# A change to a kernel

A Trainium2 kernel in raw Bass. Each change is traced through the code before it is run; then its result is given, and at the end why.

## The inputs

From the reference program:

~~~python
kernel_name = 'mk_adj_preln_d2_adj_r2_b6a19b'
~~~

The reference program's inputs, by name, type and shape:

~~~text
x: float32 [64, 128, 384]
adj: float32 [64, 128, 128]
L0_gnn_Wq: float32 [384, 384]
L0_gnn_Wk: float32 [384, 384]
L0_gnn_Wv: float32 [384, 384]
L0_gnn_bv: float32 [384]
L0_gnn_Wo: float32 [384, 384]
L0_gnn_bo: float32 [384]
L1_gnn_W_left: float32 [2, 384, 384]
L1_gnn_W_right: float32 [2, 384, 384]
L1_gnn_W_lin: float32 [2, 384, 384]
L1_gnn_b_lin: float32 [2, 384]
L1_gnn_ln_a: float32 [2, 384]
L1_gnn_ln_b: float32 [2, 384]
~~~

## The kernel

This version passes the check below. Parts that the changes do not touch are left out, as marked.

~~~python
from contextlib import ExitStack
import concourse.bass as bass
from concourse import mybir
ALU = mybir.AluOpType
ACT = mybir.ActivationFunctionType
F32 = mybir.dt.float32
F32R = mybir.dt.float32r
F16 = mybir.dt.float16
P = 128
H = 384
C = H // P
G = 2
T = G * P
NH = 12
D = H // NH
HC = P // D
DA = D + 1
HL = H + 2
L = 2
HI, LO = 0, 1
LN_EPS = 1e-5
GNN_EPS = 1e-3
SUM_EPS = 1e-10
Q_SCALE = H ** -0.5 / 2 * 8
K_SCALE = 1 / 8
TEMPER = H ** 0.5
WQ, WK, WV, WO = range(4)
def w_left(l):
    return 4 + 3 * l
def w_right(l):
    return 5 + 3 * l
def w_lin(l):
    return 6 + 3 * l
NW = 4 + 3 * L
BANK = {
# ... lines 36 to 38 left out
    3: ["N10", "S03", "S12", "QK1", "HTa"],
    4: ["HL10", "S02", "S11", "PV0", "PV1", "HTb"],
    5: ["N11", "S01", "N02", "HL01", "OT0", "OT1"],
    6: ["T2b", "AT", "C10", "N00", "T1b", "C00"],
    7: ["U1", "N01", "S13", "C01", "V0"],
}
ORDER = {
# ... lines 46 to 48 left out
    "PE": [
        ("WO1", 0), ("N10", -1), ("N11", -1), ("N12", -1), ("HL10", -1), ("T2b", 0), ("T2a", 0), ("U1", -1), ("S02", 1),
        ("S00", 1), ("S01", 1), ("S03", 1), ("HL11", -1), ("AT", 0), ("N01", 0), ("S10", 1), ("C11", -1), ("C10", -1),
        ("N02", 0), ("T1a", 2), ("N00", 0), ("S12", 1), ("S11", 1), ("HL00", 0), ("S13", 1), ("HL01", 0), ("T1b", 2), ("U0", 0),
        ("PV0", 1), ("QK0", 2), ("QK1", 2), ("C00", 0), ("C01", 0), ("QK2", 2), ("OT0", 1), ("V0", 2), ("PV1", 1), ("WO0", 1),
        ("OT1", 1), ("HTb", 0), ("HTa", 0), ("V1", 2)],
    "ACT": [
# ... lines 56 to 61 left out
    "DVE": [
# ... lines 63 to 67 left out
        ("S10", 1), ("S12", 1), ("HL00", 0), ("T1b", 2), ("U0.m", 0), ("y0", -1), ("U0.w", 0), ("pl10", 1), ("U0.d", 0),
        ("y1", -1), ("U0.dh", 0), ("PV0.r", 1), ("U0.dl", 0), ("HL01", 0), ("PV0.n", 1), ("pl11", 1), ("PV0.o", 1), ("C00", 0),
        ("C01", 0), ("gst00", 0), ("gst01", 0), ("gag0", 0), ("QK1", 2), ("QK0", 2), ("OT0", 1), ("r01", 1), ("PV1.r", 1),
        ("PV1.n", 1), ("PV1.o", 1), ("WO0", 1), ("OT1", 1)],
# ... lines 72 to 75 left out
HEAD = {
# ... lines 77 to 83 left out
    "PE": [
        ("S01", 0), ("T1a", 0), ("T1b", 0), ("S02", 0), ("QK1", 0), ("QK0", 0), ("QK2", 0), ("V0", 0), ("S00", 0), ("S03", 0),
        ("V1", 0), ("S11", 0), ("T1b", 1), ("S12", 0), ("S10", 0), ("S13", 0), ("T1a", 1), ("AT", 0), ("QK0", 1), ("PV0", 0),
        ("QK1", 1), ("QK2", 1), ("V0", 1), ("OT0", 0), ("PV1", 0), ("WO0", 0), ("OT1", 0), ("V1", 1), ("WO1", 0), ("S02", 1),
        ("S00", 1), ("S01", 1), ("S03", 1), ("T2b", 0), ("T2a", 0), ("N02", 0), ("N01", 0), ("N00", 0), ("S12", 1), ("S10", 1),
        ("S11", 1), ("T1a", 2), ("HL00", 0), ("S13", 1), ("T1b", 2), ("U0", 0), ("QK0", 2), ("PV0", 1), ("HL01", 0), ("QK1", 2),
        ("C00", 0), ("C01", 0), ("QK2", 2), ("OT0", 1), ("PV1", 1), ("V0", 2), ("WO0", 1), ("OT1", 1), ("HTb", 0), ("HTa", 0),
        ("V1", 2), ("WO1", 1), ("N10", 0), ("N11", 0), ("N12", 0), ("T2a", 1), ("HL10", 0), ("S01", 2), ("U1", 0), ("S00", 2),
        ("S02", 2), ("T2b", 1), ("S03", 2), ("HL11", 0), ("AT", 1), ("N01", 1), ("C10", 0), ("C11", 0), ("N02", 1), ("N00", 1),
        ("S11", 2), ("T1a", 3), ("S12", 2), ("S10", 2), ("HL00", 1), ("S13", 2), ("HL01", 1), ("T1b", 3), ("U0", 1), ("PV0", 2),
        ("QK0", 3), ("QK1", 3), ("C01", 1), ("C00", 1), ("QK2", 3), ("OT0", 2), ("V0", 3), ("PV1", 2), ("WO0", 2), ("OT1", 2),
        ("HTb", 1), ("HTa", 1), ("V1", 3)],
# ... lines 96 to 110 left out
    "DVE": [
        ("ln1_st", 0), ("ln1_ag", 0), ("ln1_st", 1), ("ln1_ag", 1), ("w0", 0), ("w1", 0), ("T1a", 0), ("T1b", 0), ("w2", 0),
        ("w3", 0), ("w4", 0), ("w5", 0), ("QK1", 0), ("QK0", 0), ("QK2", 0), ("w6", 0), ("va0", 0), ("S03", 0), ("S02", 0),
        ("S01", 0), ("w7", 0), ("S00", 0), ("pl01", 0), ("va1", 0), ("S13", 0), ("T1b", 1), ("pl00", 0), ("T1a", 1), ("S10", 0),
        ("S12", 0), ("S11", 0), ("V0", 0), ("V1", 0), ("r00", 0), ("pl11", 0), ("PV0.r", 0), ("PV0.n", 0), ("PV0.o", 0),
        ("const", 0), ("pl10", 0), ("w8", 0), ("w9", 0), ("r01", 0), ("va0", 1), ("QK0", 1), ("OT0", 0), ("PV1.r", 0),
        ("PV1.n", 0), ("PV1.o", 0), ("WO0", 0), ("V0", 1), ("OT1", 0), ("QK2", 1), ("QK1", 1), ("va1", 1), ("WO1", 0),
        ("ln2_st", 0), ("ln2_ag", 0), ("S02", 1), ("S01", 1), ("S03", 1), ("ln1_st", 2), ("S00", 1), ("r00", 1), ("T2b", 0),
        ("T2a", 0), ("ln1_ag", 2), ("pl01", 1), ("V1", 1), ("pl00", 1), ("N02", 0), ("N01", 0), ("N00", 0), ("T1a", 2),
        ("S10", 1), ("T1b", 2), ("S11", 1), ("S12", 1), ("U0.m", 0), ("U0.w", 0), ("S13", 1), ("pl10", 1), ("HL00", 0),
        ("PV0.r", 1), ("U0.d", 0), ("U0.dh", 0), ("pl11", 1), ("U0.dl", 0), ("HL01", 0), ("PV0.n", 1), ("PV0.o", 1), ("C00", 0),
        ("C01", 0), ("gst00", 0), ("gst01", 0), ("gag0", 0), ("QK0", 2), ("OT0", 1), ("QK2", 2), ("r01", 1), ("PV1.r", 1),
        ("PV1.n", 1), ("PV1.o", 1), ("QK1", 2), ("WO0", 1), ("va0", 2), ("OT1", 1), ("HTb.h", 0), ("HTb.l", 0), ("HTa.h", 0),
# ... lines 124 to 127 left out
        ("S10", 2), ("S12", 2), ("S11", 2), ("S13", 2), ("HL00", 1), ("T1b", 3), ("HL01", 1), ("U0.m", 1), ("y0", 0),
        ("U0.w", 1), ("pl10", 2), ("r00", 2), ("U0.d", 1), ("PV0.r", 2), ("U0.dh", 1), ("U0.dl", 1), ("PV0.n", 2), ("y1", 0),
        ("pl11", 2), ("PV0.o", 2), ("C01", 1), ("C00", 1), ("gst01", 1), ("gst00", 1), ("gag0", 1), ("QK0", 3), ("QK1", 3),
        ("r01", 2), ("OT0", 2), ("PV1.r", 2), ("PV1.n", 2), ("PV1.o", 2), ("WO0", 2), ("OT1", 2)],
    "POOL": [
# ... lines 133 to 136 left out
TAIL = {
# ... lines 138 to 141 left out
    "PE": [
        ("WO1", -3), ("N10", -4), ("N11", -4), ("N12", -4), ("T2a", -3), ("HL10", -4), ("U1", -4), ("S02", -2), ("S01", -2),
        ("S00", -2), ("T2b", -3), ("S03", -2), ("HL11", -4), ("AT", -3), ("N01", -3), ("C10", -4), ("C11", -4), ("N02", -3),
        ("S11", -2), ("N00", -3), ("S10", -2), ("T1a", -1), ("S12", -2), ("HL00", -3), ("S13", -2), ("HL01", -3), ("T1b", -1),
        ("U0", -3), ("PV0", -2), ("QK0", -1), ("QK1", -1), ("C01", -3), ("C00", -3), ("OT0", -2), ("QK2", -1), ("V0", -1),
        ("PV1", -2), ("WO0", -2), ("OT1", -2), ("HTb", -3), ("HTa", -3), ("V1", -1), ("WO1", -2), ("N10", -3), ("N11", -3),
        ("N12", -3), ("HL10", -3), ("T2a", -2), ("T2b", -2), ("U1", -3), ("S01", -1), ("S02", -1), ("S00", -1), ("S03", -1),
        ("HL11", -3), ("AT", -2), ("N01", -2), ("C11", -3), ("C10", -3), ("N02", -2), ("S11", -1), ("S10", -1), ("N00", -2),
        ("S12", -1), ("S13", -1), ("HL00", -2), ("U0", -2), ("HL01", -2), ("PV0", -1), ("C01", -2), ("C00", -2), ("OT0", -1),
        ("PV1", -1), ("WO0", -1), ("OT1", -1), ("HTb", -2), ("HTa", -2), ("WO1", -1), ("N10", -2), ("N11", -2), ("N12", -2),
        ("HL10", -2), ("T2a", -1), ("U1", -2), ("T2b", -1), ("HL11", -2), ("AT", -1), ("N01", -1), ("C10", -2), ("C11", -2),
# ... lines 153 to 169 left out
    "DVE": [
# ... lines 171 to 175 left out
        ("S10", -2), ("S13", -2), ("S11", -2), ("S12", -2), ("HL01", -3), ("T1b", -1), ("r00", -2), ("HL00", -3), ("U0.m", -3),
        ("y0", -4), ("U0.w", -3), ("pl10", -2), ("PV0.r", -2), ("U0.d", -3), ("PV0.n", -2), ("U0.dh", -3), ("PV0.o", -2),
        ("U0.dl", -3), ("y1", -4), ("pl11", -2), ("C01", -3), ("C00", -3), ("r01", -2), ("gst01", -3), ("gst00", -3),
        ("gag0", -3), ("OT0", -2), ("QK1", -1), ("QK0", -1), ("PV1.r", -2), ("PV1.n", -2), ("PV1.o", -2), ("WO0", -2),
# ... lines 180 to 184 left out
        ("S12", -1), ("S13", -1), ("U0.m", -2), ("HL00", -2), ("U0.w", -2), ("pl10", -1), ("U0.d", -2), ("y1", -3),
        ("U0.dh", -2), ("HL01", -2), ("PV0.r", -1), ("U0.dl", -2), ("PV0.n", -1), ("pl11", -1), ("y0", -3), ("C01", -2),
        ("C00", -2), ("gst01", -2), ("gst00", -2), ("PV0.o", -1), ("gag0", -2), ("V1", -1), ("OT0", -1), ("r01", -1),
        ("PV1.r", -1), ("PV1.n", -1), ("PV1.o", -1), ("WO0", -1), ("OT1", -1), ("HTb.h", -2), ("HTb.l", -2), ("HTa.h", -2),
        ("HTa.l", -2), ("WO1", -1), ("ln2_st", -1), ("ln2_ag", -1), ("N10", -2), ("N11", -2), ("N12", -2), ("T2a", -1),
# ... lines 190 to 202 left out
FIRST, LAST = 2, 3
SPLIT_JOBS = (["T1a", "T1b", "QK0", "QK1", "QK2",
              "OT0", "OT1", "T2a", "T2b"] + [f"N{l}{k}" for l in range(L) for k in range(3)] +
              [f"HL{l}{j}" for l in range(L) for j in range(G)])
CONST_LOADS = 5 + 2 * C
def build(nc, x_d, adj_d, w_d, bias_d, bo_d, lna_d, lnb_d, out_d):
    NG = x_d.shape[0] // G
    assert x_d.shape[1] == P and x_d.shape[2] == H and NG % 2 == 0
    def program(engine):
        rounds = [(step, first + ahead) for first in range(FIRST, NG - LAST) for step, ahead in ORDER[engine]]
        return HEAD[engine] + rounds + [(step, NG + back) for step, back in TAIL[engine]]
    def turns(engine, steps):
        return {at: n + 1 for n, at in enumerate(x for x in program(engine) if x[0] in steps)}
# ... lines 216 to 220 left out
    with ExitStack() as ctx:
        def sb(name, shape, dt=F32):
            return ctx.enter_context(nc.sbuf_tensor(name, shape, dt))
        def sem(name):
            return ctx.enter_context(nc.semaphore(name))
        banks = {b: ctx.enter_context(nc.psum_tensor(f"bank{b}", [P, 512], F32)) for b in BANK}
        s_full = {b: sem(f"full{b}") for b in BANK}
        s_free = {b: sem(f"free{b}") for b in BANK}
        s_hi = sem("hi")
        W = sb("weights", [P, NW, 2, C, H], F32R)
        ident = sb("ident", [P, P])
        bv_all = sb("bv_all", [P, H])
        bl_all = sb("bl_all", [P, L, H])
        bo_all = sb("bo_all", [P, H])
        lna_all = sb("lna_all", [P, H])
        lnb_all = sb("lnb_all", [P, H])
        lna_col = sb("lna_col", [P, C])
        lnb_col = sb("lnb_col", [P, C])
        x_sb = sb("x_sb", [P, 2, G, H])
        adj_sb = sb("adj_sb", [P, 2, G, P])
        hA = sb("hA", [P, 2, C, T], F32R)
        qk = sb("qk", [P, 2, 2, 2 * C, T], F16)
        xn1 = sb("xn1", [P, G, H])
        v_sum = sb("v_sum", [P, G, H])
        v2 = sb("v2", [P, 2, G, NH, DA], F16)
        prob = sb("prob", [P, NH, P])
        pp = sb("prob_parts", [P, 2, NH, P], F16)
        pT = sb("pT", [P, 2, NH, P], F16)
        o_sb = sb("o_sb", [P, G, H])
        oT = sb("oT", [P, 2, C, P], F32R)
        x1 = sb("x1", [P, 2, G, H])
        rmin = sb("rmin", [P, G, NH])
        row0 = sb("row0", [P, G, NH])
        rinv = sb("rinv", [P, G, NH])
        h0 = sb("h0", [P, 2, C, T], F32R)
        h1 = sb("h1", [P, 2, C, T], F32R)
        n2 = sb("n2", [P, 2, 2, C, T], F32R)
        hl = sb("hl", [P, 2, G, HL], F32R)
        work = sb("work", [P, C * T])
        tu = work[:, 0:2 * T].rearrange("p (g s i) -> p g s i", g=G, s=2)
        wu = work[:, 2 * T:3 * T].rearrange("p (g i) -> p g i", g=G)
        hx = work[:, :].rearrange("p (c t) -> p c t", c=C)
        dT = sb("dT", [P, 2, G, P], F32R)
        c_sb = sb("c_sb", [P, G, H])
        mask = sb("mask", [P, G, 2, P])
        adjT = sb("adjT", [P, G, P])
        norms = ("ln1", "ln2", "gnn")
        stats = {k: sb(f"stats_{k}", [P, G, 6]) for k in norms}
        mv = {k: sb(f"mv_{k}", [P, G, 2]) for k in norms}
        spread = {k: sb(f"spread_{k}", [P, G]) for k in norms}
        less_mean = {k: sb(f"less_mean_{k}", [P, G]) for k in norms}
        scale = {k: sb(f"scale_{k}", [P, G]) for k in norms}
        shift = {k: sb(f"shift_{k}", [P, G]) for k in norms}
        minus_half = sb("minus_half", [P, G])
        half = sb("half", [P, G])
        minus_one = sb("minus_one", [P, G])
        row_sums = sb("row_sums", [P, 2, G])
        sums, dsum = row_sums[:, 0, :], row_sums[:, 1, :]
        carrier = sb("carrier", [P, 4 + G * HC])
        s_wload = [sem(f"weight_in{i}") for i in range(5)]
        s_setup, s_carrier = sem("setup"), sem("carrier")
        s_whi, s_wlo, s_const, s_cload, s_bvload, s_gconst = (sem(n) for n in ("w_hi", "w_lo", "consts", "const_load", "value_bias_load", "gp_consts"))
        s_vhi, s_vlo = ([sem(f"value_{n}{j}") for j in range(G)] for n in ("hi", "lo"))
        s_xin = [sem("x_in0"), sem("x_in1")]
        s_adjin = [sem("adj_in0"), sem("adj_in1")]
        s_ln = {k: sem(f"scale_shift_{k}") for k in ("ln1", "ln2")}
        s_xn1 = [sem(f"xn1_{j}") for j in range(G)]
        s_xn2 = [sem(f"xn2_{j}") for j in range(G)]
        s_xbo = [sem(f"x_plus_bo{j}") for j in range(G)]
        s_exp = [[sem(f"exps{j}{a}") for a in range(HC)] for j in range(G)]
        s_part = [[sem(f"prob_{n}{b}") for b in range(2)] for n in ("hi", "lo")]
        s_turned = [[sem(f"prob_turned_{n}{b}") for b in range(2)] for n in ("hi", "lo")]
        s_stats = {k: sem(f"stats_{k}") for k in ("ln1", "ln2")}
        s_aggr = {k: sem(f"aggr_{k}") for k in ("ln1", "ln2")}
        s_row0 = [sem(f"row0_{j}") for j in range(G)]
        s_recip = [sem(f"sum_inverse{j}") for j in range(G)]
        s_rinv = [sem(f"negated_inverse{j}") for j in range(G)]
        s_mask = [sem("mask_left"), sem("mask_right")]
        s_w, s_e, s_d, s_dhi, s_dlo = ([sem(f"{n}{l}") for l in range(L)] for n in ("u_sum", "exp_u", "delta", "delta_hi", "delta_lo"))
        s_gst = [[sem(f"gnn_stats{l}{j}") for j in range(G)] for l in range(L)]
        s_gag = [sem(f"gnn_aggr{l}") for l in range(L)]
        s_gn = [sem(f"gnn_scale{l}") for l in range(L)]
        s_z = [sem(f"normed{j}") for j in range(G)]
        s_z0 = [sem(f"normed_first{j}") for j in range(G)]
        s_dsum = [[sem(f"delta_sum{l}{j}") for j in range(G)] for l in range(L)]
        s_h1hi = {ab: sem(f"h1_hi_{ab}") for ab in "ab"}
        s_h1lo = {ab: sem(f"h1_lo_{ab}") for ab in "ab"}
        s_za, s_zb, s_y = ([sem(f"{n}{j}") for j in range(G)] for n in ("scaled", "shifted", "result"))
        s_out = [sem("out0"), sem("out1")]
        s_chain = {k: sem(f"pool_chain_{k}") for k in ("ln1", "ln2", "gnn0", "gnn1")}
        ones_zeros = work[:, 3 * P:3 * P + 4 * G].rearrange("p (s g k) -> p s g k", s=2, g=G)
        LOADS = ((0, 2), (1, 3), (2, 1), (3, 0), (4, 2), (5, 3), (6, 1), (7, 0), (8, 4), (9, 0))
        STAGE_OF = dict(LOADS)
        def staged(m):
            flat = (x1[:, :, :, :].rearrange("p k g h -> p (k g h)")[:, 0:C * H],
                    pT[:, :, :, :].rearrange("p s h q -> p (s h q)").bitcast(F32)[:, 0:C * H],
                    prob[:, :, :].rearrange("p h q -> p (h q)")[:, 0:C * H],
                    pp[:, :, :, :].rearrange("p s h q -> p (s h q)").bitcast(F32)[:, 0:C * H],
                    qk[:, 1, :, :, :].rearrange("p s c t -> p (s c t)").bitcast(F32)[:, 0:C * H])[STAGE_OF[m]]
            return flat.rearrange("p (c o) -> p c o", c=C)
        def wait_load(eng, m):
            eng.wait_ge(s_wload[STAGE_OF[m]], 16 * len([k for k in range(m + 1) if STAGE_OF[k] == STAGE_OF[m]]))
        def ge(eng, s, value):
            if value <= 0:
                return
            eng.wait_ge(s, value)
        def bank(job):
            return banks[bank_of[job]]
        def full(job):
            return s_full[bank_of[job]]
        def free(job):
            return s_free[bank_of[job]]
        def wait_filled(eng, job, g):
            if g >= 0:
                eng.wait_ge(full(job), fill_turn[job, g])
        def wait_drained(eng, job, g):
            if g >= 0:
                eng.wait_ge(free(job), fill_turn[job, g])
        def wait_bank(eng, job, g):
            ge(eng, free(job), fill_turn[job, g] - 1)
        def wait_hi(eng, job, g):
            eng.wait_ge(s_hi, hi_turn[job, g])
        PARTS = [(HI, HI), (HI, LO), (LO, HI)]
        block = ctx.enter_context(nc.Block())
        @block.sync
        def _(sp):
            def run(step, g):
                p, n = g % 2, g // 2
                if step[0] == "w":
                    m = int(step[1])
                    before = [k for k in range(m) if STAGE_OF[k] == STAGE_OF[m]]
                    if before:
                        sp.wait_ge(s_wlo, before[-1] + 1)
                    sp.dma_start(staged(m), w_d[m].rearrange("(c p) o -> p c o", p=P)).then_inc(s_wload[STAGE_OF[m]], 16)
                elif step == "ld_x":
                    for j in range(G):
                        wait_drained(sp, f"WO{j}", g - 2)
                    sp.dma_start(x_sb[:, p, :, :], x_d[g * G:(g + 1) * G, :, :].rearrange("g p h -> p g h")).then_inc(s_xin[p], 16)
                elif step == "ld_adj":
                    for j in range(G):
                        for a in range(HC):
                            wait_drained(sp, f"S{j}{a}", g - 2)
                    wait_filled(sp, "AT", g - 2)
                    ge(sp, s_mask[1], g - 1)
                    sp.dma_start(adj_sb[:, p, :, :], adj_d[g * G:(g + 1) * G, :, :].rearrange("g p h -> p g h")).then_inc(s_adjin[p], 16)
                elif step[:2] == "pt":
                    part, j, b = "hl".index(step[2]), int(step[3]), int(step[4])
                    hs = slice(2 * b * C, 2 * (b + 1) * C)
                    if g == 0:
                        sp.wait_ge(s_wlo, 7)
                    sp.wait_ge(s_part[part][b], G * g + j + 1)
                    if j == 0:
                        wait_filled(sp, "PV1", g - 1)
                    else:
                        wait_filled(sp, "PV0", g)
                    sp.dma_start_transpose(pT[:, part, hs, :], pp[:, part, hs, :].rearrange("p h q -> p (h q)")).then_inc(s_turned[part][b], 16)
                elif step == "out":
                    for j in range(G):
                        sp.wait_ge(s_y[j], g + 1)
                    sp.dma_start(out_d[g * G:(g + 1) * G, :, :].rearrange("g p h -> p g h"), x1[:, p, :, :]).then_inc(s_out[p], 16)
            for step, g in program("SP"):
                run(step, g)
            for p in range(2):
                sp.wait_ge(s_out[p], 16 * (NG // 2))
        @block.tensor
        def _(pe):
            def split_mm(out, pairs):
                for n, (lhsT, rhs) in enumerate(pairs):
                    mm = pe.matmul(out, lhsT, rhs, start=(n == 0), stop=(n == len(pairs) - 1))
                return mm
            def transposes(job, src, chunks):
                for n, c in enumerate(chunks):
                    for j in range(G):
                        mm = pe.transpose(bank(job)[:, n * T + j * P:n * T + (j + 1) * P], src[:, j, c * P:(c + 1) * P], ident[:, :])
                mm.then_inc(full(job), 1)
            def need(m, g):
                if g == 0:
                    pe.wait_ge(s_wlo, m + 1)
            def project(job, g, outs, h):
                need(max(m for m, _ in outs), g)
                for n, (m, o) in enumerate(outs):
                    mm = split_mm(bank(job)[:, n * T:(n + 1) * T],
                                  [(W[:, m, a, c, o * P:(o + 1) * P], h[:, b, c, :]) for c in range(C) for a, b in PARTS])
                mm.then_inc(full(job), 1)
            def rows(job, g, m, h, j):
                need(m, g)
                pairs = [(h[:, a, c, j * P:(j + 1) * P], W[:, m, b, c, :]) for c in range(C) for a, b in PARTS]
                split_mm(bank(job)[:, 0:H], pairs).then_inc(full(job), 1)
            def wait_h(l, g):
                if l == 0:
                    wait_drained(pe, "T2a", g)
                    wait_drained(pe, "T2b", g)
                else:
                    pe.wait_ge(s_h1lo["a"], g + 1)
                    pe.wait_ge(s_h1lo["b"], g + 1)
            def run(step, g):
                p, n = g % 2, g // 2
                wait_bank(pe, step, g)
                if step in ("T1a", "T1b"):
                    for j in range(G):
                        pe.wait_ge(s_xn1[j], g + 1)
                    transposes(step, xn1, {"T1a": (0, 1), "T1b": (2,)}[step])
                elif step[:2] == "QK":
                    k = int(step[2])
                    wait_drained(pe, "T1a", g)
                    wait_drained(pe, "T1b", g)
                    outs = [(WQ, 0), (WQ, 1), (WQ, 2), (WK, 0), (WK, 1), (WK, 2)][2 * k:2 * k + 2]
                    project(step, g, outs, hA)
                elif step[0] == "V":
                    wait_drained(pe, "T1a", g)
                    wait_drained(pe, "T1b", g)
                    rows(step, g, WV, hA, int(step[1]))
                elif step[0] == "S":
                    j, last = int(step[1]), int(step[2])
                    if last == HC - 1:
                        for k in range(3):
                            wait_drained(pe, f"QK{k}", g)
                        js = slice(j * P, (j + 1) * P)
                        for c in range(C):
                            for n, (u, v) in enumerate(PARTS):
                                for a in range(HC):
                                    rs = slice(a * D, (a + 1) * D)
                                    mm = pe.matmul(bank(f"S{j}{a}")[:, c * P:(c + 1) * P], qk[rs, g % 2, u, c, js], qk[rs, g % 2, v, C + c, js],
                                                   start=(n == 0), stop=(n == len(PARTS) - 1))
                                    if (c, n) == (C - 1, len(PARTS) - 1):
                                        mm.then_inc(full(f"S{j}{a}"), 1)
                elif step[:2] == "PV":
                    j = int(step[2])
                    pe.wait_ge(s_vlo[j], g + 1)
                    for part in (HI, LO):
                        for b in range(2):
                            pe.wait_ge(s_turned[part][b], 16 * (G * g + j + 1))
                    for h in range(NH):
                        for n, (a, b) in enumerate(PARTS):
                            mm = pe.matmul(bank(step)[:, h * DA:(h + 1) * DA], pT[:, a, h % HC * C + h // HC, :], v2[:, b, j, h, :],
                                           start=(h == 0 and n == 0), stop=(n == 2), skip_group_check=True)
                    mm.then_inc(full(step), 1)
                elif step[:2] == "OT":
                    j = int(step[2])
                    wait_drained(pe, f"PV{j}", g)
                    for c in range(C):
                        mm = pe.transpose(bank(step)[:, c * P:(c + 1) * P], o_sb[:, j, c * P:(c + 1) * P], ident[:, :])
                    mm.then_inc(full(step), 1)
                elif step[:2] == "WO":
                    wait_drained(pe, f"OT{step[2]}", g)
                    rows(step, g, WO, oT, 0)
                elif step in ("T2a", "T2b"):
                    for j in range(G):
                        pe.wait_ge(s_xn2[j], g + 1)
                    transposes(step, o_sb, {"T2a": (0, 1), "T2b": (2,)}[step])
                elif step == "AT":
                    pe.wait_ge(s_adjin[p], 16 * (n + 1))
                    for j in range(G):
                        mm = pe.transpose(bank(step)[:, j * P:(j + 1) * P], adj_sb[:, p, j, :], ident[:, :])
                    mm.then_inc(full(step), 1)
                elif step[0] == "N":
                    l, k = int(step[1]), int(step[2])
                    wait_h(l, g)
                    outs = [(m(l), c) for m in (w_left, w_right) for c in range(C)][2 * k:2 * k + 2]
                    project(step, g, outs, (h0, h1)[l])
                elif step[:2] == "HL":
                    l, j = int(step[2]), int(step[3])
                    wait_h(l, g)
                    rows(step, g, w_lin(l), (h0, h1)[l], j)
                elif step[0] == "U":
                    l = int(step[1])
                    h = (h0, h1)[l]
                    for k in range(3):
                        wait_drained(pe, f"N{l}{k}", g)
                    for j in range(G):
                        tok = slice(j * P, (j + 1) * P)
                        mm = split_mm(bank(step)[:, j * 2 * P:(j + 1) * 2 * P],
                                      [(h[:, a, c, tok], n2[:, b, :, c, tok]) for c in range(C) for a, b in PARTS])
                    mm.then_inc(full(step), 1)
                elif step[0] == "C":
                    l, j = int(step[1]), int(step[2])
                    if g == 0 and l == 0:
                        pe.wait_ge(s_const, 1)
                    pe.wait_ge(s_dlo[l], g + 1)
                    wait_drained(pe, f"HL{l}{j}", g)
                    split_mm(bank(step)[:, 0:HL], [(dT[:, a, j, :], hl[:, b, j, :]) for a, b in PARTS]).then_inc(full(step), 1)
                elif step in ("HTa", "HTb"):
                    for j in range(G):
                        pe.wait_ge(s_z0[j], g + 1)
                    transposes(step, c_sb, {"HTa": (0, 1), "HTb": (2,)}[step])
            pe.wait_ge(s_gconst, 1)
            for step, g in program("PE"):
                run(step, g)
        @block.scalar
        def _(act):
            def hi(job, grp, out, cols, pattern=None, **kw):
                wait_filled(act, job, grp)
                src = bank(job)[:, 0:cols]
                if pattern:
                    src = src.rearrange(pattern, **kw)
                act.activation(out, src, ACT.Copy).then_inc(s_hi, 1)
            def run(step, g):
                p = g % 2
                if step[0] == "w":
                    m = int(step[1])
                    wait_load(act, m)
                    act.activation(W[:, m, HI, :, :], staged(m), ACT.Copy, scale={WQ: Q_SCALE, WK: K_SCALE}.get(m, 1.0)).then_inc(s_whi, 1)
                elif step[:4] == "xn1_":
                    j = int(step[4])
                    act.wait_ge(s_ln["ln1"], g + 1)
                    act.activation(xn1[:, j, :], x_sb[:, p, j, :], ACT.Relu, bias=shift["ln1"][:, j:j + 1], scale=scale["ln1"][:, j:j + 1]).then_inc(s_xn1[j], 1)
                elif step == "T1a":
                    hi(step, g, hA[:, HI, 0:2, :], 2 * T, "p (c t) -> p c t", c=2)
                elif step == "T1b":
                    hi(step, g, hA[:, HI, 2, :], T)
                elif step[:2] == "QK":
                    k = int(step[2])
                    if g == 1:
                        act.wait_ge(s_wlo, 9)
                    hi(step, g, qk[:, p, HI, 2 * k:2 * k + 2, :], 2 * T, "p (c t) -> p c t", c=2)
                elif step[0] == "V":
                    j = int(step[1])
                    wait_filled(act, f"PV{j}", g - 1)
                    wait_drained(act, step, g)
                    act.activation(v2[:, HI, j, :, 0:D], v_sum[:, j, :].rearrange("p (h d) -> p h d", h=NH), ACT.Copy).then_inc(s_vhi[j], 1)
                elif step[0] == "x" and len(step) == 3:
                    j, a = int(step[1]), int(step[2])
                    wait_drained(act, f"S{j}{a}", g)
                    for h in range(a, NH, HC):
                        e = act.activation(prob[:, a * C + h // HC, :], prob[:, a * C + h // HC, :], ACT.Exp, bias=rmin[:, j, h:h + 1], scale=-1.0)
                    e.then_inc(s_exp[j][a], 1)
                elif step[:2] == "ph":
                    j, b = int(step[2]), int(step[3])
                    hs = slice(2 * b * C, 2 * (b + 1) * C)
                    for a in (2 * b, 2 * b + 1):
                        act.wait_ge(s_exp[j][a], g + 1)
                    ge(act, s_turned[HI][b], 16 * (G * g + j))
                    if g == 0:
                        act.wait_ge(s_wlo, 6)
                    act.activation(pp[:, HI, hs, :], prob[:, hs, :], ACT.Copy).then_inc(s_part[HI][b], 1)
                elif step[:2] == "OT":
                    j = int(step[2])
                    hi(step, g, oT[:, HI, :, :], H, "p (c q) -> p c q", c=C)
                elif step[:4] == "xn2_":
                    j = int(step[4])
                    act.wait_ge(s_ln["ln2"], g + 1)
                    act.activation(o_sb[:, j, :], x1[:, p, j, :], ACT.Relu, bias=shift["ln2"][:, j:j + 1], scale=scale["ln2"][:, j:j + 1]).then_inc(s_xn2[j], 1)
                elif step == "T2a":
                    hi(step, g, h0[:, HI, 0:2, :], 2 * T, "p (c t) -> p c t", c=2)
                elif step == "T2b":
                    hi(step, g, h0[:, HI, 2, :], T)
                elif step == "AT":
                    ge(act, s_d[1], g)
                    wait_filled(act, "AT", g)
                    act.activation(adjT[:, :, :], bank("AT")[:, 0:T].rearrange("p (g i) -> p g i", g=G), ACT.Copy).then_inc(free("AT"), 1)
                elif step[0] == "N":
                    l, k = int(step[1]), int(step[2])
                    hi(step, g, n2[:, HI, :, :, :].rearrange("p s c t -> p (s c) t")[:, 2 * k:2 * k + 2, :], 2 * T, "p (c t) -> p c t", c=2)
                elif step[:2] == "HL":
                    l, j = int(step[2]), int(step[3])
                    hi(step, g, hl[:, HI, j, 0:H], H)
                elif step in ("U0.e", "U1.e"):
                    l = int(step[1])
                    act.wait_ge(s_w[l], g + 1)
                    act.activation(wu, wu, ACT.Exp, scale=1 / TEMPER).then_inc(s_e[l], 1)
                elif step[:3] == "z0_":
                    j = int(step[3])
                    act.wait_ge(s_gn[0], g + 1)
                    act.activation(c_sb[:, j, :], c_sb[:, j, :], ACT.Identity, bias=shift["gnn"][:, j:j + 1],
                                   scale=scale["gnn"][:, j:j + 1]).then_inc(s_z0[j], 1)
                elif step[:3] == "z1_":
                    j = int(step[3])
                    act.wait_ge(s_gn[1], g + 1)
                    act.activation(c_sb[:, j, :], c_sb[:, j, :], ACT.Identity, bias=shift["gnn"][:, j:j + 1],
                                   scale=scale["gnn"][:, j:j + 1]).then_inc(s_z[j], 1)
                elif step in ("HTa", "HTb"):
                    if g == 0:
                        act.wait_ge(s_cload, 16 * CONST_LOADS)
                    wait_filled(act, step, g)
                    for n, c in enumerate({"HTa": (0, 1), "HTb": (2,)}[step]):
                        r = act.activation(hx[:, c, :], bank(step)[:, n * T:(n + 1) * T], ACT.Relu, bias=lnb_col[:, c:c + 1], scale=lna_col[:, c:c + 1])
                    r.then_inc(free(step), 1)
            for step, g in program("ACT"):
                run(step, g)
        @block.vector
        def _(dve):
            def make_constants():
                dve.wait_ge(s_gconst, 2)
                dve.tensor_copy(hl[:, :, :, H:HL], ones_zeros).then_inc(s_const, 1)
            def take_wait(at):
                dve.memset(carrier[:, at:at + 1], 0.0).then_inc(s_carrier, 1)
            def lo(job, grp, out, hi_part, cols, pattern=None, **kw):
                wait_hi(dve, job, grp)
                src = bank(job)[:, 0:cols]
                if pattern:
                    src = src.rearrange(pattern, **kw)
                dve.tensor_tensor(out, src, hi_part if hi_part.dtype == F16 else hi_part.bitcast(F32), ALU.subtract).then_inc(free(job), 1)
            def aggregate(k):
                take_wait(norms.index(k))
                for j in range(G):
                    ag = dve.bn_aggr(mv[k][:, j, :], stats[k][:, j, :])
                return ag
            def run(step, g):
                p, n = g % 2, g // 2
                if step[0] == "w":
                    m = int(step[1])
                    dve.wait_ge(s_whi, m + 1)
                    dve.scalar_tensor_tensor(out=W[:, m, LO, :, :], in0=staged(m), scalar={WQ: Q_SCALE, WK: K_SCALE}.get(m, 1.0),
                                             in1=W[:, m, HI, :, :].bitcast(F32), op0=ALU.mult, op1=ALU.subtract).then_inc(s_wlo, 1)
                elif step == "const":
                    make_constants()
                elif step == "ln1_st":
# ... lines 628 to 797 left out
            def make_constants():
                pool.memset(v2[:, HI, :, :, D:DA], 1.0).then_inc(s_setup, 1)
                pool.memset(v2[:, LO, :, :, D:DA], 0.0).then_inc(s_setup, 1)
                pool.memset(ones_zeros, 0.0).then_inc(s_setup, 1)
                pool.wait_ge(s_setup, 7)
                pool.memset(ones_zeros[:, HI, :, 0:1], 1.0).then_inc(s_setup, 1)
                pool.wait_ge(s_setup, 8)
                pool.engine_nop().then_inc(s_gconst, 1)
            def load_value_bias():
                pool.dma_start(bv_all[:, :], bias_d[0].unsqueeze(0).to_broadcast([P, H])).then_inc(s_bvload, 16)
            def load_constants():
                for dst, src in ((bl_all[:, 0, :], bias_d[1]), (bl_all[:, 1, :], bias_d[2]), (bo_all[:, :], bo_d), (lna_all[:, :], lna_d[1]), (lnb_all[:, :], lnb_d[1])):
                    pool.dma_start(dst, src.unsqueeze(0).to_broadcast([P, H])).then_inc(s_cload, 16)
                for dst, src in ((lna_col, lna_d[0]), (lnb_col, lnb_d[0])):
                    for c in range(C):
                        pool.dma_start(dst[:, c:c + 1], src[c * P:(c + 1) * P].rearrange("(p a) -> p a", a=1)).then_inc(s_cload, 16)
            def rsqrt(k, g):
                pool.wait_ge(s_aggr[k], g + 1)
                for normed in {"ln1": s_xn1, "ln2": s_xn2}[k]:
                    ge(pool, normed, g)
                pool.tensor_scalar(less_mean[k][:, :], mv[k][:, :, 0], -1.0, None, ALU.mult)
                pool.tensor_scalar(spread[k][:, :], mv[k][:, :, 1], LN_EPS, None, ALU.add).then_inc(s_chain[k], 1)
                pool.wait_ge(s_chain[k], 2 * g + 1)
                pool.tensor_tensor(scale[k][:, :], spread[k][:, :], minus_half[:, :], ALU.pow).then_inc(s_chain[k], 1)
                pool.wait_ge(s_chain[k], 2 * g + 2)
                pool.tensor_tensor(shift[k][:, :], less_mean[k][:, :], scale[k][:, :], ALU.mult).then_inc(s_ln[k], 1)
# ... lines 824 to 877 left out
def kernel(x, adj, L0_gnn_Wq, L0_gnn_Wk, L0_gnn_Wv, L0_gnn_bv, L0_gnn_Wo, L0_gnn_bo, L1_gnn_W_left, L1_gnn_W_right,
# ... lines 879 to 882 left out
    def rows_of(w):
        return np.ascontiguousarray(w)
# ... lines 885 to 893 left out
    args = [nc.dram_tensor(n, a.shape, mybir.dt.from_np(a.dtype), kind="ExternalInput").ap() for n, a in arrays.items()]
    out = nc.dram_tensor("out", arrays["x"].shape, F32, kind="ExternalOutput").ap()
# ... lines 896 to 899 left out
~~~

## The check

Each version is built for the chip and then run in the instruction-level simulator with its race detector on. The run must end, and the outputs must be finite and agree with the reference within bounds. A version can fail by a data race, a semaphore race, a deadlock, NaN or inf, wrong values, a read of memory that it has not written, or a refusal by the build. The simulator fills memory that was never written with NaN and refuses most reads of bytes that still belong to an earlier tile. The race detector takes semaphore waits and drains, with what follows from them, as order. Queue order serves between TensorE's matmuls and transposes, except in the row-tile case below; on another engine it does not order a compute instruction's write after an earlier compute instruction's read, whatever the distance. It also counts as data races, when nothing orders them, two engines on one PSUM bank and 32-partition quadrant, reads included; two matmuls from different row tiles of one tiling mode into one bank and quadrant; and two Pool instructions in which different Q7 cores both read or both write the same 16 partitions, the cores being counted from each operand's start partition. A wait on an engine's compute instruction covers its earlier compute instructions. Most reads of SBUF or PSUM bytes last written under another tensor's name are refused, padding included.

## Change 1, to the kernel above

~~~diff
--- before.py
+++ after.py
@@ -424,6 +424,8 @@
                     k = int(step[2])
                     wait_drained(pe, "T1a", g)
                     wait_drained(pe, "T1b", g)
+                    if k == 0:
+                        wait_filled(pe, "PV0", g - 1)
                     outs = [(WQ, 0), (WQ, 1), (WQ, 2), (WK, 0), (WK, 1), (WK, 2)][2 * k:2 * k + 2]
                     project(step, g, outs, hA)
                 elif step[0] == "V":
~~~

### Trace

1. The diff has one hunk, in the `step[:2] == "QK"` branch of the TensorE `run`. For `k == 0` it adds `wait_filled(pe, "PV0", g - 1)` after the two `wait_drained` calls on T1a and T1b, and before `project`. It touches the semaphore `full4` (PV0 is in `BANK[4]`: "HL10", "S02", "S11", "PV0", "PV1", "HTb") and the TensorE queue. No buffer, shape or index changes.

2. What does the wait do? `wait_filled` is `if g >= 0: eng.wait_ge(full(job), fill_turn[job, g])`. For QK0 of g = 0 the argument is -1, so nothing is emitted. From g = 1 it blocks TensorE until `full4` reaches the turn of PV0 for g - 1. The build of `fill_turn` is left out. However, `turns` is printed and counts program entries from 1, and `wait_bank` uses `fill_turn[job, g] - 1` as the count of earlier jobs of the bank. So the number is the job's ordinal among the fills of its bank.

3. Who increments `full4`? Every printed fill increment sits on a TensorE instruction: `mm.then_inc(full(step), 1)` for PV, `split_mm(...).then_inc(full(job), 1)` in `rows`, `mm.then_inc(full(job), 1)` in `transposes`, and the S increment `mm.then_inc(full(f"S{j}{a}"), 1)`. The waiter is also TensorE. Is the PV0 of group g - 1 therefore always earlier in TensorE's program than QK0 of group g? The order lists decide it.

4. Steady state, from `ORDER["PE"]`: `("PV0", 1), ("QK0", 2), ("QK1", 2)`. For first = 2 that is PV0 of 3, then QK0 of 4. The wait for PV0 of 3 follows its producer, so it only delays until that matmul completes. In the tail, `("PV0", -2), ("QK0", -1)` has the same order. The rounds and the tail close for this wait.

5. First trips, from `HEAD["PE"]`: QK0 of 0 emits no wait. Next comes `("S13", 0), ("T1a", 1), ("AT", 0), ("QK0", 1), ("PV0", 0),`. Here QK0 of 1 stands directly before PV0 of 0. The added line makes it wait for the fill of PV0 of 0, which TensorE has not yet issued.

6. Could other fills of bank 4 bring `full4` to that value first? Entries of bank 4 before this point in HEAD are `("S02", 0)` and `("S11", 0)`. HC = 128 // 32 = 4, so their matmuls are emitted at `("S03", 0)` and `("S13", 0)`, both earlier. That gives `full4` = 2. PV0 of 0 is the third fill, so the wait asks for 3. HL10, HTb and PV1 do not occur earlier in the list; PV1 of 0 comes after PV0 of 0. The value stays at 2.

7. Could PV0 of 0 pass the blocked wait on TensorE? The Trainium skill's TensorE page lets the queue pull only LDWEIGHTS ahead and states that matmuls start and complete in program order. The wait sits in the same instruction stream in front of QK0's matmuls, and the increment is on PV0's last matmul behind them. Nothing can post it, so TensorE stops for good at QK0 of 1.

8. Does this propagate? VectorE, ScalarE and the SP queue run on until they need a TensorE fill that never comes, for example `("PV0.r", 0)` or `("QK0", 1)` on VectorE. No other engine's program increments `full4`, judging by the printed lines; parts of the VectorE `run` and of Pool are left out. The name scheme puts VectorE on `free`, as `lo` does with `.then_inc(free(job), 1)`, and an extra increment of `full4` elsewhere would break the exact turns that the waits rely on.

9. A second place has the same shape: HEAD also has `("U0", 0), ("QK0", 2), ("PV0", 1)`, again QK0 before the PV0 it would wait for. It is never reached.

10. Does some other fault come first? Before QK0 of 1 no instruction differs from the unchanged kernel, since the g = 0 call emits nothing. The wait adds no access, and its semaphore has TensorE as its one producer, so neither a data race nor a semaphore race arises from it.

11. Weighing: the self-wait of TensorE on its own next job, `full4` at 2 against a required 3, occurs on every schedule and is met early in the head. The run is forecast to stop in a deadlock.

Verdict before the run: it deadlocks (chance of passing: 2 in 100).

### Result

The version deadlocked.

~~~text
DeadlockException: Deadlock detected!
simulate(): machine quiescent with 49 timeline(s) still parked — deadlock:
  core 0 I-1566: parked on SemWait { wait: SyncWait { sync_type: semaphore, id: 104, ant_name: Some("full4"), wait_mode: sem_ge_imm, wait_value: Some(3), wait_reg: None }, receive_overhead_ns: 29 }
  core 0 I-1583: parked on DeviceAcqu
~~~

## Trying a fix

Steps 5 to 7 found it: I-1566, parked on `full4` at 3, is TensorE at `("QK0", 1)`, waiting for the third bank 4 fill, `("PV0", 0)`, next in its own list. Step 9's `("QK0", 2), ("PV0", 1)` needs the same swap, which keeps the new wait.

~~~diff
--- before.py
+++ after.py
@@ -84,8 +84,8 @@
     "PE": [
         ("S01", 0), ("T1a", 0), ("T1b", 0), ("S02", 0), ("QK1", 0), ("QK0", 0), ("QK2", 0), ("V0", 0), ("S00", 0), ("S03", 0),
-        ("V1", 0), ("S11", 0), ("T1b", 1), ("S12", 0), ("S10", 0), ("S13", 0), ("T1a", 1), ("AT", 0), ("QK0", 1), ("PV0", 0),
+        ("V1", 0), ("S11", 0), ("T1b", 1), ("S12", 0), ("S10", 0), ("S13", 0), ("T1a", 1), ("AT", 0), ("PV0", 0), ("QK0", 1),
         ("QK1", 1), ("QK2", 1), ("V0", 1), ("OT0", 0), ("PV1", 0), ("WO0", 0), ("OT1", 0), ("V1", 1), ("WO1", 0), ("S02", 1),
         ("S00", 1), ("S01", 1), ("S03", 1), ("T2b", 0), ("T2a", 0), ("N02", 0), ("N01", 0), ("N00", 0), ("S12", 1), ("S10", 1),
-        ("S11", 1), ("T1a", 2), ("HL00", 0), ("S13", 1), ("T1b", 2), ("U0", 0), ("QK0", 2), ("PV0", 1), ("HL01", 0), ("QK1", 2),
+        ("S11", 1), ("T1a", 2), ("HL00", 0), ("S13", 1), ("T1b", 2), ("U0", 0), ("PV0", 1), ("QK0", 2), ("HL01", 0), ("QK1", 2),
         ("C00", 0), ("C01", 0), ("QK2", 2), ("OT0", 1), ("PV1", 1), ("V0", 2), ("WO0", 1), ("OT1", 1), ("HTb", 0), ("HTa", 0),
         ("V1", 2), ("WO1", 1), ("N10", 0), ("N11", 0), ("N12", 0), ("T2a", 1), ("HL10", 0), ("S01", 2), ("U1", 0), ("S00", 2),
~~~

Every QK0 from group 1 on now follows the PV0 it waits for. QK0 is outside bank 4, so no turn within a bank changes. The risk is that PV0 needs something behind QK0 elsewhere. On VectorE `PV0.r` precedes QK0 both times; ScalarE's QK0 of 1 also waits for `w8`, behind `("PV0.r", 0)`. ScalarE's left-out order around QK0 of 2 is a small remaining risk. Chance of passing: 92 in 100.

The patched version passed the check.

The pass confirms that the two swaps together remove the deadlock; neither was tested alone, and the patched version was not run on a chip. The message does not name the engine of I-1566: ScalarE's `("V0", 1)` and the SP queue's `pt` steps with j = 1 of group 0 also wait for `full4` at 3, so that I-1566 is TensorE is inferred from the trace. All these waits lack the same increment, the one on PV0 of 0. The patch cures the fault and keeps the whole wait. It gives up issuing QK0 of groups 1 and 2 ahead of PV0 in the head. The forecast's ScalarE argument rests partly on the left-out body of `PV0.r`, which likely waits for PV0's fill. The printed rounds and tail need no swap.

## Why change 1 failed

The deciding rule comes from the code: PV0's increment, `mm.then_inc(full(step), 1)`, must stand ahead of the wait in TensorE's stream. The Trainium skill's architecture overview gives each engine its own instruction stream. Before the change, QK0 waited for nothing of PV0, so the head could put it first. A chip would hang too (not run): the skill's debugging page names unsatisfiable semaphore waits as a cause.

The trace in hindsight. The forecast of the trace was right. Steps 5 and 6 decided it. Step 2 took the left-out `fill_turn` as an ordinal from `turns`; the run's wait value fits that. Step 8 leaned on partly left-out VectorE and Pool lines for the claim that nobody else raises `full4`; the deadlock shows that no sufficient increment arrived. Step 9's second place was real but never reached in the failing version; in the patched version its two entries are swapped, and the wait there is met.

To carry over. When a wait on an engine's own fill is added to a software-pipelined program, find the awaited step in that engine's HEAD, ORDER and TAIL lists separately: the order in the rounds need not hold in the head.
